# Graph network layer with edge scatter-add, residual update and layer normalisation

A Trainium2 kernel in raw Bass, and a series of changes to it. Each change is traced through the code, then its result is given.

The kernel is written for five engines, with an explicit semaphore behind every wait. A first phase over 50 node blocks multiplies `xT` by the node weights on tensor, adds `nb1` on vector and stores the rows into `table`. A second phase over 98 edge groups gathers source and destination rows on gpsimd, runs the edge network on tensor and scalar, sums repeated sources within each pair of tiles, and adds `q_sum` into `table` by accumulating indirect DMAs, counted by `s_scattered`. A third phase waits for all these additions, then reloads `table` and `x` by blocks, applies SiLU and the output weights, forms twice x plus the update in `y`, and normalises each row into `y_out`. Most working buffers come in pairs, and waits on counts from two blocks or groups earlier guard their reuse.

## The reference

~~~python
import numpy as np
import jax
import jax.numpy as jnp
def _softmax(x, axis=-1):
    return jax.nn.softmax(x, axis=axis)
def _gelu(x):
    return jax.nn.gelu(x, approximate=True)
def _silu(x):
    return jax.nn.silu(x)
def _sigmoid(x):
    return jax.nn.sigmoid(x)
def _layernorm(x, axis=-1, eps=1e-05):
    m = jnp.mean(x, axis=axis, keepdims=True)
    v = jnp.var(x, axis=axis, keepdims=True)
    return (x - m) / jnp.sqrt(v + eps)
def _scatter_add(tgt, idx, src, axis=0):
    return tgt.at[idx].add(src)
def _segment_sum(src, seg, n):
    return jax.ops.segment_sum(src, seg, n)
kernel_name = 'mk_gnn_resnorm_d1_gnn_r32_52b116'
def setup_inputs(seed: int=0):
    np.random.seed(seed)
    _w = jnp.asarray
    def _rec_inputs():
        import jax
        import jax.numpy as jnp
        _gk = jax.random.key(seed)
        x = -0.000202 + 1 * jax.random.normal(jax.random.fold_in(_gk, 1), (50000, 128), jnp.float32)
        src = jax.random.randint(jax.random.fold_in(_gk, 2), (50000,), 0, 50000, jnp.int32)
        dst = jax.random.randint(jax.random.fold_in(_gk, 3), (50000,), 0, 50000, jnp.int32)
        _o = jnp.argsort(dst, stable=True)
        src = src[_o]
        dst = dst[_o]
        edge_attr_16 = 0.000254156 + 0.999948 * jax.random.normal(jax.random.fold_in(_gk, 11), (50000, 16), jnp.float32)
        return (x, src, dst, edge_attr_16)
    x, src, dst, edge_attr_16 = _rec_inputs()
    def _L0_gnn_setup():
        import jax, jax.numpy as jnp
        import numpy as np
        N = 50000
        E = 25000
        D = 128
        DE = 16
        key = jax.random.key(seed)
        ks = jax.random.split(key, 12)
        def lin(k, fan_in, fan_out):
            bound = 1.0 / np.sqrt(fan_in)
            kw, kb = jax.random.split(k)
            W = jax.random.uniform(kw, (fan_in, fan_out), jnp.float32, -bound, bound)
            b = jax.random.uniform(kb, (fan_out,), jnp.float32, -bound, bound)
            return (W, b)
        x = jax.random.normal(ks[0], (N, D), jnp.float32)
        edge_index = jax.random.randint(ks[1], (2, E), 0, N, jnp.int64)
        edge_attr = jax.random.normal(ks[2], (E, DE), jnp.float32)
        eW1, eb1 = lin(ks[3], 2 * D + DE, D)
        eW2, eb2 = lin(ks[4], D, D)
        nW1, nb1 = lin(ks[5], 2 * D, D)
        nW2, nb2 = lin(ks[6], D, D)
        return {'x': x, 'edge_index': edge_index, 'edge_attr': edge_attr, 'eW1': eW1, 'eb1': eb1, 'eW2': eW2, 'eb2': eb2, 'nW1': nW1, 'nb1': nb1, 'nW2': nW2, 'nb2': nb2}
    _L0_gnn_all = _L0_gnn_setup()
    _L0_gnn_in = {k: v for k, v in _L0_gnn_all.items() if k in ('eW1', 'eb1', 'eW2', 'eb2', 'nW1', 'nb1', 'nW2', 'nb2')}
    del _L0_gnn_all
    return {'x': x, 'src': src, 'dst': dst, 'edge_attr_16': edge_attr_16, 'L0_gnn_eW1': _L0_gnn_in['eW1'], 'L0_gnn_eb1': _L0_gnn_in['eb1'], 'L0_gnn_eW2': _L0_gnn_in['eW2'], 'L0_gnn_eb2': _L0_gnn_in['eb2'], 'L0_gnn_nW1': _L0_gnn_in['nW1'], 'L0_gnn_nb1': _L0_gnn_in['nb1'], 'L0_gnn_nW2': _L0_gnn_in['nW2'], 'L0_gnn_nb2': _L0_gnn_in['nb2']}
def reference(x, src, dst, edge_attr_16, L0_gnn_eW1, L0_gnn_eb1, L0_gnn_eW2, L0_gnn_eb2, L0_gnn_nW1, L0_gnn_nb1, L0_gnn_nW2, L0_gnn_nb2):
    import jax
    import jax.numpy as jnp
    def _L0_gnn_ref(x, edge_index, edge_attr, eW1, eb1, eW2, eb2, nW1, nb1, nW2, nb2):
        import jax, jax.numpy as jnp
        import numpy as np
        N = 50000
        E = 25000
        D = 128
        DE = 16
        row, col = (edge_index[0], edge_index[1])
        edge_input = jnp.concatenate([x[row], x[col], edge_attr], axis=-1)
        h = jax.nn.silu(edge_input @ eW1 + eb1)
        m_ij = jax.nn.silu(h @ eW2 + eb2)
        agg = jax.ops.segment_sum(m_ij, row, num_segments=x.shape[0])
        node_input = jnp.concatenate([x, agg], axis=-1)
        update = jax.nn.silu(node_input @ nW1 + nb1) @ nW2 + nb2
        return x + update
    edge_index = jnp.stack([src, dst])
    x = _layernorm(x + _L0_gnn_ref(x, edge_index, edge_attr_16, L0_gnn_eW1, L0_gnn_eb1, L0_gnn_eW2, L0_gnn_eb2, L0_gnn_nW1, L0_gnn_nb1, L0_gnn_nW2, L0_gnn_nb2), axis=-1)
    return x
_drawn_inputs = setup_inputs
def setup_inputs(seed=0):
    import zlib
    import numpy as np
    out = dict(_drawn_inputs(seed))
    spreads = {}
    factors = {'edge_attr_16': 8.0,
     'L0_gnn_eW1': 8.0,
     'L0_gnn_eb1': 23.045,
     'L0_gnn_eW2': 7.953,
     'L0_gnn_eb2': 54.405,
     'L0_gnn_nb1': 8.0,
     'L0_gnn_nb2': 3.605}
    for name, (base, spread) in spreads.items():
        noise = np.random.default_rng([zlib.crc32(name.encode()), seed]).standard_normal(out[name].shape)
        drawn = base * np.exp(spread * noise) if base else spread * noise
        out[name] = jnp.asarray(drawn.astype(out[name].dtype))
    for name, factor in factors.items():
        out[name] = (out[name] * factor).astype(out[name].dtype)
    return out
~~~

## The kernel

This version passes the check below.

~~~python
from contextlib import ExitStack
import concourse.bass as bass
from concourse import mybir
P = 128
D = 128
TILES = 4
GROUP = TILES * P
ROWS = 8
BLOCK = ROWS * P
EPS = 1e-5
F32 = mybir.dt.float32
I32 = mybir.dt.int32
ALU = mybir.AluOpType
ACT = mybir.ActivationFunctionType
def edge_split(E):
    full = E // GROUP
    rest = E - full * GROUP
    return full, TILES - 1, rest // (TILES - 1)
def node_split(N):
    full = N // BLOCK
    rest = N - full * BLOCK
    return full, [(P, 4), ((rest - 4 * P) // 3, 3)]
def gnn_kernel(nc, x, xT, src, gather_idx, attrT, w1s, w1d, w1a, eb1, w2, eb2, nw1a, nb1, nw1b, nw2, nb2, out):
    N = x.shape[0]
    E = src.shape[0]
    DE = attrT.shape[0]
    FULL, LAST_TILES, LAST_P = edge_split(E)
    GROUPS = FULL + 1
    BLOCKS, ENDS = node_split(N)
    SCATTERED_ALL = 16 * (FULL * TILES + LAST_TILES)
    assert FULL % 2 == 1 and BLOCKS % 2 == 0
    assert FULL * GROUP + LAST_TILES * LAST_P == E
    assert BLOCKS * BLOCK + sum(p * r for p, r in ENDS) == N
    table = nc.dram_tensor("table", (N + GROUP, D), F32, kind="Internal").ap()
    with ExitStack() as ctx:
        def sb(name, shape, dt=F32):
            return ctx.enter_context(nc.sbuf_tensor(name, shape, dt))
        def sem(name):
            return ctx.enter_context(nc.semaphore(name))
        psum = [ctx.enter_context(nc.psum_tensor(f"psum{i}", [P, BLOCK], F32)) for i in range(4)]
        w_src, w_dst, w_e2, w_self, w_agg, w_out = (
            sb(n, [P, D]) for n in ("w_src", "w_dst", "w_e2", "w_self", "w_agg", "w_out"))
        w_attr = sb("w_attr", [DE, D])
        b_e1, b_e2 = sb("b_e1", [P, 1]), sb("b_e2", [P, 1])
        b_n1, b_n2 = sb("b_n1", [P, D]), sb("b_n2", [P, D])
        half_n2 = sb("half_n2", [P, D])
        zero = sb("zero", [P, TILES * D])
        ones = sb("ones", [P, P])
        gate_in, gate = sb("gate_in", [1, 1]), sb("gate", [1, 1])
        ident = sb("ident", [P, P])
        earlier = sb("earlier", [P, 2 * P])
        waste_i = sb("waste_i", [P, TILES], I32)
        waste = sb("waste", [P, TILES])
        minus_half = sb("minus_half", [P, ROWS])
        xT_in = [sb(f"xT_in{s}", [P, BLOCK]) for s in range(2)]
        t_new = [sb(f"t_new{s}", [P, BLOCK]) for s in range(2)]
        gidx = [sb(f"gidx{s}", [P, 2 * TILES], I32) for s in range(2)]
        x_src = [sb(f"x_src{s}", [P, TILES * D]) for s in range(2)]
        x_dst = [sb(f"x_dst{s}", [P, TILES * D]) for s in range(2)]
        src_row = [sb(f"src_row{s}", [P, GROUP], I32) for s in range(2)]
        src_col = [sb(f"src_col{s}", [P, TILES], I32) for s in range(2)]
        attr = [sb(f"attr{s}", [DE, GROUP]) for s in range(2)]
        src_f = [sb(f"src_f{s}", [P, TILES]) for s in range(2)]
        xsT = [sb(f"xsT{s}", [P, GROUP]) for s in range(2)]
        xdT = [sb(f"xdT{s}", [P, GROUP]) for s in range(2)]
        hT = [sb(f"hT{s}", [P, GROUP]) for s in range(2)]
        mT = [sb(f"mT{s}", [P, GROUP]) for s in range(2)]
        q = [sb(f"q{s}", [P, GROUP]) for s in range(2)]
        q_sum = [sb(f"q_sum{s}", [P, GROUP]) for s in range(2)]
        same = [sb(f"same{s}", [P, TILES // 2, 3 * P]) for s in range(2)]
        junk = sb("junk", [P, TILES, 2 * P])
        repeats = [sb(f"repeats{s}", [P, TILES]) for s in range(2)]
        to_waste = [sb(f"to_waste{s}", [P, TILES]) for s in range(2)]
        put_off = [sb(f"put_off{s}", [P, TILES]) for s in range(2)]
        sidx = [sb(f"sidx{s}", [P, TILES], I32) for s in range(2)]
        t_in = [sb(f"t_in{s}", [P, BLOCK]) for s in range(2)]
        x_in = [sb(f"x_in{s}", [P, BLOCK]) for s in range(2)]
        uT = [sb(f"uT{s}", [P, BLOCK]) for s in range(2)]
        base = [sb(f"base{s}", [P, BLOCK]) for s in range(2)]
        y = [sb(f"y{s}", [P, BLOCK]) for s in range(2)]
        y_out = [sb(f"y_out{s}", [P, BLOCK]) for s in range(2)]
        stats = [sb(f"stats{s}", [P, ROWS, 6]) for s in range(2)]
        moments = [sb(f"moments{s}", [P, ROWS, 2]) for s in range(2)]
        var_eps = [sb(f"var_eps{s}", [P, ROWS]) for s in range(2)]
        rstd = [sb(f"rstd{s}", [P, ROWS]) for s in range(2)]
        s_weights = sem("s_weights")
        s_zero, s_ones, s_consts, s_waste_i, s_waste = (
            sem("s_zero"), sem("s_ones"), sem("s_consts"), sem("s_waste_i"), sem("s_waste"))
        s_half_n2, s_gate_in, s_gate = sem("s_half_n2"), sem("s_gate_in"), sem("s_gate")
        s_waste_rows = sem("s_waste_rows")
        s_xT_in = [sem(f"s_xT_in{s}") for s in range(2)]
        s_table_mm, s_t_new = sem("s_table_mm"), sem("s_t_new")
        s_t_stored = [sem(f"s_t_stored{s}") for s in range(2)]
        s_gidx = [sem(f"s_gidx{s}") for s in range(2)]
        s_edge_in = [sem(f"s_edge_in{s}") for s in range(2)]
        s_gathered = [sem(f"s_gathered{s}") for s in range(2)]
        s_src_turned, s_dst_turned = sem("s_src_turned"), sem("s_dst_turned")
        s_xsT, s_xdT = sem("s_xsT"), sem("s_xdT")
        s_h_mm, s_hT, s_m_mm, s_mT = sem("s_h_mm"), sem("s_hT"), sem("s_m_mm"), sem("s_mT")
        s_q_mm, s_q, s_sum_mm, s_q_sum = sem("s_q_mm"), sem("s_q"), sem("s_sum_mm"), sem("s_q_sum")
        s_src_f, s_same, s_repeats, s_put_off, s_sidx = (
            sem("s_src_f"), sem("s_same"), sem("s_repeats"), sem("s_put_off"), sem("s_sidx"))
        s_scattered = sem("s_scattered")
        s_node_in = [sem(f"s_node_in{s}") for s in range(2)]
        s_t_turned, s_uT, s_upd_mm, s_base, s_y = sem("s_t_turned"), sem("s_uT"), sem("s_upd_mm"), sem("s_base"), sem("s_y")
        s_stats, s_moments, s_var_eps, s_rstd, s_y_out = (
            sem("s_stats"), sem("s_moments"), sem("s_var_eps"), sem("s_rstd"), sem("s_y_out"))
        s_out = [sem(f"s_out{s}") for s in range(2)]
        WEIGHT_LOADS = 11
        def wait(eng, s, value):
            if not isinstance(value, int) or value > 0:
                eng.wait_ge(s, value)
        def blocks(eng, step):
            def at(b, half, s, shape=(P, ROWS), n0=None):
                step(b, half, s, *shape, b * BLOCK if n0 is None else n0)
            for b in range(2):
                at(b, 0, b)
            with eng.Fori(1, BLOCKS // 2) as k:
                for s in range(2):
                    at(k * 2 + s, k, s)
            n0 = BLOCKS * BLOCK
            for b, shape in enumerate(ENDS, BLOCKS):
                at(b, b // 2, b % 2, shape, n0)
                n0 += shape[0] * shape[1]
        def groups(eng, step):
            for g in range(2):
                step(g, 0, g)
            with eng.Fori(1, FULL // 2 - 1) as k:
                for s in range(2):
                    step(k * 2 + s, k, s)
            for g in range(FULL - 3, GROUPS):
                step(g, g // 2, g % 2)
        def shape_of(g):
            return (LAST_TILES, LAST_P) if isinstance(g, int) and g == FULL else (TILES, P)
        def pairs_of(tiles):
            return [[t for t in (a, a + 1) if t < tiles] for a in range(0, tiles, 2)]
        def rows_of(ap, n0, p, r):
            return ap[bass.ds(n0, p * r), :].rearrange("(p r) d -> p (r d)", p=p)
        def mm_view(g_psum):
            return g_psum[:, 0:GROUP], g_psum[:, GROUP:2 * GROUP]
        p_src, p_dst = mm_view(psum[0])
        p_h, p_m = mm_view(psum[1])
        p_q, p_sum = mm_view(psum[2])
        block = ctx.enter_context(nc.Block())
        @block.sync
        def _(sp):
            for dst_sb, src_dram in ((w_self, nw1a), (w_src, w1s), (w_dst, w1d), (w_attr, w1a), (w_e2, w2),
                                     (w_agg, nw1b), (w_out, nw2)):
                sp.dma_start(dst_sb[:], src_dram).then_inc(s_weights, 16)
            for dst_sb, src_dram in ((b_e1, eb1), (b_e2, eb2)):
                sp.dma_start(dst_sb[:], src_dram.rearrange("(p a) -> p a", a=1)).then_inc(s_weights, 16)
            for dst_sb, src_dram in ((b_n1, nb1), (b_n2, nb2)):
                sp.dma_start(dst_sb[:], src_dram.partition_broadcast(P)).then_inc(s_weights, 16)
            sp.wait_ge(s_zero, 1)
            sp.dma_start(rows_of(table, N, P, TILES), zero[:]).then_inc(s_waste_rows, 16)
            def load_gidx(g, half, s):
                wait(sp, s_gathered[s], half * (2 * TILES * 16))
                sp.dma_start(gidx[s][:], gather_idx[g]).then_inc(s_gidx[s], 16)
            load_gidx(0, 0, 0)
            load_gidx(1, 0, 1)
            def load_xT(b, half, s, p, r, n0):
                wait(sp, s_table_mm, b - 1)
                sp.dma_start(xT_in[s][:, 0:p * r], xT[:, bass.ds(n0, p * r)]).then_inc(s_xT_in[s], 16)
            blocks(sp, load_xT)
            def load_edges(g, half, s):
                tiles, p = shape_of(g)
                n = tiles * p
                wait(sp, s_h_mm, g - 1)
                wait(sp, s_sidx, g - 1)
                e0 = g * GROUP
                sp.dma_start(attr[s][:, 0:n], attrT[:, bass.ds(e0, n)]).then_inc(s_edge_in[s], 16)
                sp.dma_start(src_row[s][:, 0:n], src[bass.ds(e0, n)].partition_broadcast(P)).then_inc(s_edge_in[s], 16)
                sp.dma_start(src_col[s][:], gather_idx[g][:, 0:TILES]).then_inc(s_edge_in[s], 16)
                if not isinstance(g, int) or g + 2 < GROUPS:
                    load_gidx(g + 2, half + 1, s)
            groups(sp, load_edges)
            sp.wait_ge(s_scattered, SCATTERED_ALL)
            def load_nodes(b, half, s, p, r, n0):
                wait(sp, s_t_turned, b - 1)
                wait(sp, s_base, b - 1)
                sp.dma_start(t_in[s][0:p, 0:r * D], rows_of(table, n0, p, r)).then_inc(s_node_in[s], 16)
                sp.dma_start(x_in[s][0:p, 0:r * D], rows_of(x, n0, p, r)).then_inc(s_node_in[s], 16)
            blocks(sp, load_nodes)
            ends = BLOCKS + len(ENDS)
            for s in range(2):
                sp.wait_ge(s_out[s], 16 * ((ends - s + 1) // 2))
        @block.gpsimd
        def _(pool):
            pool.memset(zero[:], 0.0).then_inc(s_zero, 1)
            pool.memset(ones[:], 1.0).then_inc(s_ones, 1)
            pool.memset(earlier[:, 0:P], 1.0).then_inc(s_consts, 1)
            pool.memset(minus_half[:], -0.5).then_inc(s_consts, 1)
            pool.memset(gate_in[:], 0.0).then_inc(s_gate_in, 1)
            pool.iota(waste_i[:], [[P, TILES]], base=N, channel_multiplier=1).then_inc(s_waste_i, 1)
            pool.wait_ge(s_zero, 1)
            pool.wait_ge(s_ones, 1)
            pool.affine_select(out=ident[:], in_=zero[:, 0:P], compare_op=ALU.not_equal, fill=1.0, base=0,
                               pattern=[[-1, P]], channel_multiplier=1).then_inc(s_consts, 1)
            pool.affine_select(out=earlier[:, P:2 * P], in_=ones[:], compare_op=ALU.is_gt, fill=0.0, base=0,
                               pattern=[[-1, P]], channel_multiplier=1).then_inc(s_consts, 1)
            def gather(g, half, s, some):
                tiles, p = shape_of(g)
                for t in some:
                    if t >= tiles:
                        continue
                    for rows, col in ((x_src[s], t), (x_dst[s], TILES + t)):
                        pool.indirect_dma_start(
                            rows[0:p, t * D:(t + 1) * D], None, x[:, :],
                            bass.IndirectOffsetOnAxis(ap=gidx[s][0:p, col:col + 1], axis=0),
                        ).then_inc(s_gathered[s], 16)
            def gather_wait(g, half, s):
                wait(pool, s_gidx[s], (half + 1) * 16)
                wait(pool, s_src_turned, g - 1)
                wait(pool, s_dst_turned, g - 1)
            for g in range(2):
                gather_wait(g, 0, g)
                gather(g, 0, g, range(TILES))
            def table_ready():
                for s in range(2):
                    pool.wait_ge(s_t_stored[s], 16 * (BLOCKS // 2 + 1))
                pool.wait_ge(s_waste_rows, 16)
                pool.wait_ge(s_gate_in, 1)
            def step(g, half, s):
                adds = not (isinstance(g, int) and g == 0)
                more = not isinstance(g, int) or g + 2 < GROUPS
                if isinstance(g, int) and g == 1:
                    table_ready()
                if more:
                    gather_wait(g + 2, half + 1, s)
                if adds:
                    wait(pool, s_sidx, g)
                    wait(pool, s_q_sum, g)
                tiles, p = shape_of(g - 1)
                for n, pair in enumerate(pairs_of(TILES)):
                    if adds:
                        wait(pool, s_scattered, (g - 1) * (TILES * 16) + n * 32)
                        wait(pool, s_gate, (g - 1) * 2 + n)
                        pool.tensor_tensor(gate[:], gate_in[:], gate_in[:], ALU.add).then_inc(s_gate, 1)
                        for t in pair:
                            if t < tiles:
                                pool.indirect_dma_start(
                                    table[:, :], bass.IndirectOffsetOnAxis(ap=sidx[1 - s][0:p, t:t + 1], axis=0),
                                    q_sum[1 - s][0:p, t * D:(t + 1) * D], None, compute_op=ALU.add,
                                ).then_inc(s_scattered, 16)
                    if more:
                        gather(g + 2, half + 1, s, pair)
            groups(pool, step)
            step(GROUPS, GROUPS // 2, GROUPS % 2)
            pool.wait_ge(s_half_n2, 1)
            def node(b, half, s, p, r, n0):
                n = r * D
                wait(pool, s_node_in[s], (half + 1) * 32)
                wait(pool, s_y, b - 1)
                bias = half_n2[0:p, :].unsqueeze(1).to_broadcast([p, r, D])
                v = lambda a: a[0:p, 0:n].rearrange("p (r d) -> p r d", r=r)
                pool.tensor_tensor(v(base[s]), v(x_in[s]), bias, ALU.add).then_inc(s_base, 1)
            def node_rstd(b, half, s, p, r, n0):
                wait(pool, s_var_eps, b + 1)
                wait(pool, s_y_out, b - 1)
                pool.tensor_tensor(rstd[s][0:p, 0:r], var_eps[s][0:p, 0:r], minus_half[0:p, 0:r],
                                   ALU.pow).then_inc(s_rstd, 1)
            def both(*a):
                node(*a)
                node_rstd(*a)
            blocks(pool, both)
        @block.tensor
        def _(pe):
            pe.wait_ge(s_weights, 16 * WEIGHT_LOADS)
            def table_mm(b, half, s, p, r, n0):
                wait(pe, s_xT_in[s], (half + 1) * 16)
                wait(pe, s_t_new, b - 1)
                for j in range(r):
                    last = nc.tensor.matmul(psum[s][0:p, j * D:(j + 1) * D], xT_in[s][:, j * p:(j + 1) * p], w_self[:],
                                            start=True, stop=True)
                last.then_inc(s_table_mm, 1)
            blocks(pe, table_mm)
            pe.wait_ge(s_t_new, BLOCKS + len(ENDS))
            pe.wait_ge(s_consts, 4)
            def turn(g, half, s):
                tiles, p = shape_of(g)
                wait(pe, s_gathered[s], half * (32 * TILES) + 32 * tiles)
                for rows, ps, read, done in ((x_src[s], p_src, s_xsT, s_src_turned), (x_dst[s], p_dst, s_xdT, s_dst_turned)):
                    wait(pe, read, g)
                    for t in range(tiles):
                        last = nc.tensor.transpose(ps[:, t * p:(t + 1) * p], rows[0:p, t * D:(t + 1) * D], ident[0:p, 0:p])
                    last.then_inc(done, 1)
            def h_mm(g, half, s):
                tiles, p = shape_of(g)
                n = tiles * p
                wait(pe, s_edge_in[s], (half + 1) * 48)
                wait(pe, s_hT, g)
                nc.tensor.matmul(p_h[:, 0:n], w_attr[:], attr[s][:, 0:n], start=True, stop=False)
                wait(pe, s_xsT, g + 1)
                nc.tensor.matmul(p_h[:, 0:n], w_src[:], xsT[s][:, 0:n], start=False, stop=False)
                wait(pe, s_xdT, g + 1)
                nc.tensor.matmul(p_h[:, 0:n], w_dst[:], xdT[s][:, 0:n], start=False, stop=True).then_inc(s_h_mm, 1)
            def m_mm(g, half, s):
                tiles, p = shape_of(g)
                n = tiles * p
                wait(pe, s_mT, g)
                wait(pe, s_hT, g + 1)
                nc.tensor.matmul(p_m[:, 0:n], w_e2[:], hT[s][:, 0:n], start=True, stop=True).then_inc(s_m_mm, 1)
            def q_mm(g, half, s):
                tiles, p = shape_of(g)
                wait(pe, s_q, g)
                wait(pe, s_mT, g + 1)
                for t in range(tiles):
                    last = nc.tensor.matmul(p_q[0:p, t * D:(t + 1) * D], mT[s][:, t * p:(t + 1) * p], w_agg[:],
                                            start=True, stop=True)
                last.then_inc(s_q_mm, 1)
            def step(g, half, s):
                first = isinstance(g, int) and g == 0
                h_mm(g, half, s)
                before = half - 1 if s == 0 else half
                if not first:
                    q_mm(g - 1, before, 1 - s)
                m_mm(g, half, s)
                if not isinstance(g, int) or g + 1 < GROUPS:
                    turn(g + 1, half + s, 1 - s)
                if not first:
                    sums(g - 1, before, 1 - s)
            def sums(g, half, s):
                tiles, p = shape_of(g)
                wait(pe, s_q_sum, g)
                wait(pe, s_same, g + 1)
                wait(pe, s_q, g + 1)
                for n, pair in enumerate(pairs_of(tiles)):
                    a = pair[0]
                    o = p_sum[0:p, a * D:(a + 1) * D]
                    last = nc.tensor.matmul(o, same[s][0:p, n, 0:p], q[s][0:p, a * D:(a + 1) * D],
                                            start=True, stop=len(pair) == 1)
                    if len(pair) == 2:
                        qb = q[s][0:p, (a + 1) * D:(a + 2) * D]
                        nc.tensor.matmul(o, same[s][0:p, n, P:P + p], qb, start=False, stop=True)
                        last = nc.tensor.matmul(p_sum[0:p, (a + 1) * D:(a + 2) * D], same[s][0:p, n, P + p:P + 2 * p], qb,
                                                start=True, stop=True)
                last.then_inc(s_sum_mm, 1)
            turn(0, 0, 0)
            groups(pe, step)
            q_mm(FULL, FULL // 2, FULL % 2)
            sums(FULL, FULL // 2, FULL % 2)
            pe.wait_ge(s_q_sum, GROUPS)
            def turn_t(b, half, s, p, r, n0):
                wait(pe, s_node_in[s], (half + 1) * 32)
                wait(pe, s_uT, b - 1)
                for j in range(r):
                    last = nc.tensor.transpose(psum[s][:, j * p:(j + 1) * p], t_in[s][0:p, j * D:(j + 1) * D], ident[0:p, 0:p])
                last.then_inc(s_t_turned, 1)
            def upd_mm(b, half, s, p, r, n0):
                wait(pe, s_uT, b + 1)
                wait(pe, s_y, b - 1)
                for j in range(r):
                    last = nc.tensor.matmul(psum[2 + s][0:p, j * D:(j + 1) * D], uT[s][:, j * p:(j + 1) * p], w_out[:],
                                            start=True, stop=True)
                last.then_inc(s_upd_mm, 1)
            def both(*a):
                turn_t(*a)
                upd_mm(*a)
            blocks(pe, both)
        @block.scalar
        def _(act):
            def store_t(b, half, s, p, r, n0):
                wait(act, s_t_new, b + 1)
                act.dma_start(rows_of(table, n0, p, r), t_new[s][0:p, 0:r * D]).then_inc(s_t_stored[s], 16)
            blocks(act, store_t)
            act.wait_ge(s_weights, 16 * WEIGHT_LOADS)
            def copy_xd(g, half, s):
                tiles, p = shape_of(g)
                n = tiles * p
                wait(act, s_dst_turned, g + 1)
                wait(act, s_h_mm, g - 1)
                nc.scalar.copy(xdT[s][:, 0:n], p_dst[:, 0:n]).then_inc(s_xdT, 1)
            def step(g, half, s):
                tiles, p = shape_of(g)
                n = tiles * p
                wait(act, s_h_mm, g + 1)
                wait(act, s_m_mm, g - 1)
                nc.scalar.activation(hT[s][:, 0:n], p_h[:, 0:n], ACT.Silu, bias=b_e1[:, 0:1]).then_inc(s_hT, 1)
                wait(act, s_m_mm, g + 1)
                wait(act, s_q_mm, g - 1)
                nc.scalar.activation(mT[s][:, 0:n], p_m[:, 0:n], ACT.Silu, bias=b_e2[:, 0:1]).then_inc(s_mT, 1)
                if not isinstance(g, int) or g + 1 < GROUPS:
                    copy_xd(g + 1, half + s, 1 - s)
            copy_xd(0, 0, 0)
            groups(act, step)
            def silu_t(b, half, s, p, r, n0):
                wait(act, s_t_turned, b + 1)
                wait(act, s_upd_mm, b - 1)
                nc.scalar.activation(uT[s][:, 0:p * r], psum[s][:, 0:p * r], ACT.Silu).then_inc(s_uT, 1)
            def store_out(b, half, s, p, r, n0):
                wait(act, s_y_out, b + 1)
                act.dma_start(rows_of(out, n0, p, r), y_out[s][0:p, 0:r * D]).then_inc(s_out[s], 16)
            def both(*a):
                silu_t(*a)
                store_out(*a)
            blocks(act, both)
        @block.vector
        def _(dve):
            dve.wait_ge(s_weights, 16 * WEIGHT_LOADS)
            nc.vector.tensor_scalar(half_n2[:], b_n2[:], 0.5, None, ALU.mult).then_inc(s_half_n2, 1)
            def add_nb1(b, half, s, p, r, n0):
                wait(dve, s_table_mm, b + 1)
                wait(dve, s_t_stored[s], half * 16)
                bias = b_n1[0:p, :].unsqueeze(1).to_broadcast([p, r, D])
                v = lambda a: a[0:p, 0:r * D].rearrange("p (r d) -> p r d", r=r)
                nc.vector.tensor_tensor(v(t_new[s]), v(psum[s]), bias, ALU.add).then_inc(s_t_new, 1)
            blocks(dve, add_nb1)
            dve.wait_ge(s_waste_i, 1)
            nc.vector.tensor_copy(waste[:], waste_i[:]).then_inc(s_waste, 1)
            dve.wait_ge(s_waste, 1)
            dve.wait_ge(s_consts, 4)
            def copy_xs(g, half, s):
                tiles, p = shape_of(g)
                n = tiles * p
                wait(dve, s_src_turned, g + 1)
                wait(dve, s_h_mm, g - 1)
                nc.vector.tensor_copy(xsT[s][:, 0:n], p_src[:, 0:n]).then_inc(s_xsT, 1)
            def copy_q(g, half, s):
                tiles, p = shape_of(g)
                wait(dve, s_q_mm, g + 1)
                wait(dve, s_sum_mm, g - 1)
                nc.vector.tensor_copy(q[s][0:p, 0:tiles * D], p_q[0:p, 0:tiles * D]).then_inc(s_q, 1)
            def copy_sum(g, half, s):
                tiles, p = shape_of(g)
                wait(dve, s_sum_mm, g + 1)
                wait(dve, s_scattered, (g - 1) * (16 * TILES))
                nc.vector.tensor_copy(q_sum[s][0:p, 0:tiles * D], p_sum[0:p, 0:tiles * D]).then_inc(s_q_sum, 1)
            def find_same(g, half, s):
                tiles, p = shape_of(g)
                wait(dve, s_edge_in[s], (half + 1) * 48)
                nc.vector.tensor_copy(src_f[s][0:p, 0:tiles], src_col[s][0:p, 0:tiles]).then_inc(s_src_f, 1)
                wait(dve, s_sum_mm, g - 1)
                dve.wait_ge(s_src_f, g + 1)
                for n, pair in enumerate(pairs_of(tiles)):
                    for i, t in enumerate(pair):
                        o = same[s][0:p, n, i * P:i * P + (i + 1) * p]
                        last = nc.vector.tensor_scalar(o, src_row[s][0:p, pair[0] * p:(t + 1) * p],
                                                       src_f[s][0:p, t:t + 1], None, ALU.is_equal)
                last.then_inc(s_same, 1)
                dve.wait_ge(s_same, g + 1)
                nc.vector.tensor_tensor(to_waste[s][0:p, 0:tiles], waste[0:p, 0:tiles], src_f[s][0:p, 0:tiles],
                                        ALU.subtract)
                for n, pair in enumerate(pairs_of(tiles)):
                    for i, t in enumerate(pair):
                        w = (i + 1) * p
                        last = nc.vector.tensor_tensor_reduce(
                            out=junk[0:p, t, 0:w], in0=same[s][0:p, n, i * P:i * P + w],
                            in1=earlier[0:p, P - i * p:P + p], scale=1.0, scalar=0.0, op0=ALU.mult, op1=ALU.add,
                            accum_out=repeats[s][0:p, t:t + 1])
                last.then_inc(s_repeats, 1)
                dve.wait_ge(s_repeats, g + 1)
                nc.vector.scalar_tensor_tensor(out=put_off[s][0:p, 0:tiles], in0=repeats[s][0:p, 0:tiles], scalar=1.0,
                                               in1=to_waste[s][0:p, 0:tiles], op0=ALU.min, op1=ALU.mult
                                               ).then_inc(s_put_off, 1)
                dve.wait_ge(s_put_off, g + 1)
                wait(dve, s_scattered, (g - 1) * (16 * TILES))
                nc.vector.tensor_tensor(sidx[s][0:p, 0:tiles], put_off[s][0:p, 0:tiles], src_f[s][0:p, 0:tiles],
                                        ALU.add).then_inc(s_sidx, 1)
            def step(g, half, s):
                before = half - 1 if s == 0 else half
                if not (isinstance(g, int) and g == 0):
                    copy_q(g - 1, before, 1 - s)
                if not isinstance(g, int) or g + 1 < GROUPS:
                    copy_xs(g + 1, half + s, 1 - s)
                if not (isinstance(g, int) and g == 0):
                    copy_sum(g - 1, before, 1 - s)
                find_same(g, half, s)
            copy_xs(0, 0, 0)
            groups(dve, step)
            copy_q(FULL, FULL // 2, FULL % 2)
            copy_sum(FULL, FULL // 2, FULL % 2)
            def norm(b, half, s, p, r, n0):
                wait(dve, s_upd_mm, b + 1)
                wait(dve, s_base, b + 1)
                nc.vector.scalar_tensor_tensor(out=y[s][0:p, 0:r * D], in0=base[s][0:p, 0:r * D], scalar=2.0,
                                               in1=psum[2 + s][0:p, 0:r * D], op0=ALU.mult, op1=ALU.add
                                               ).then_inc(s_y, 1)
                dve.wait_ge(s_y, b + 1)
                for j in range(r):
                    last = nc.vector.bn_stats(stats[s][0:p, j, :], y[s][0:p, j * D:(j + 1) * D])
                last.then_inc(s_stats, 1)
                dve.wait_ge(s_half_n2, 1)
                dve.wait_ge(s_stats, b + 1)
                for j in range(r):
                    last = nc.vector.bn_aggr(moments[s][0:p, j, :], stats[s][0:p, j, :])
                last.then_inc(s_moments, 1)
                dve.wait_ge(s_moments, b + 1)
                nc.vector.tensor_scalar(var_eps[s][0:p, 0:r], moments[s][0:p, 0:r, 1], EPS, None, ALU.add
                                        ).then_inc(s_var_eps, 1)
                dve.wait_ge(s_rstd, b + 1)
                wait(dve, s_out[s], half * 16)
                for j in range(r):
                    last = nc.vector.tensor_scalar(y_out[s][0:p, j * D:(j + 1) * D], y[s][0:p, j * D:(j + 1) * D],
                                                   moments[s][0:p, j, 0:1], rstd[s][0:p, j:j + 1],
                                                   ALU.subtract, ALU.mult)
                last.then_inc(s_y_out, 1)
            blocks(dve, norm)
def kernel(**inputs):
    import numpy as np
    import concourse.bacc as bacc
    from concourse.bass_utils import run_bass_kernel_spmd
    a = {k: np.asarray(v) for k, v in inputs.items()}
    x, src, dst = a["x"], a["src"], a["dst"]
    N, E = x.shape[0], src.shape[0]
    full, last_tiles, last_p = edge_split(E)
    def by_partition(idx):
        o = np.zeros((full + 1, P, TILES), idx.dtype)
        o[:full] = idx[:full * GROUP].reshape(full, TILES, P).transpose(0, 2, 1)
        o[full, :last_p, :last_tiles] = idx[full * GROUP:].reshape(last_tiles, last_p).T
        return o
    blocks, ends = node_split(N)
    parts, n0 = [], 0
    for p, r in [(P, ROWS)] * blocks + ends:
        parts.append(x[n0:n0 + p * r].reshape(p, r, D).transpose(2, 1, 0).reshape(D, p * r))
        n0 += p * r
    eW1, nW1 = a["L0_gnn_eW1"], a["L0_gnn_nW1"]
    arrays = {
        "x_d": x, "xT_d": np.concatenate(parts, axis=1), "src_d": src,
        "gather_idx_d": np.concatenate([by_partition(src), by_partition(dst)], axis=2),
        "attrT_d": a["edge_attr_16"].T,
        "w1s_d": eW1[:D], "w1d_d": eW1[D:2 * D], "w1a_d": eW1[2 * D:], "eb1_d": a["L0_gnn_eb1"],
        "w2_d": a["L0_gnn_eW2"], "eb2_d": a["L0_gnn_eb2"],
        "nw1a_d": nW1[:D], "nb1_d": a["L0_gnn_nb1"], "nw1b_d": nW1[D:],
        "nw2_d": a["L0_gnn_nW2"], "nb2_d": a["L0_gnn_nb2"],
    }
    arrays = {k: np.ascontiguousarray(v) for k, v in arrays.items()}
    nc = bacc.Bacc("TRN2", target_bir_lowering=False, num_devices=1)
    args = [nc.dram_tensor(k, v.shape, mybir.dt.from_np(v.dtype), kind="ExternalInput").ap() for k, v in arrays.items()]
    out = nc.dram_tensor("out", (N, D), F32, kind="ExternalOutput").ap()
    gnn_kernel(nc, *args, out)
    r = run_bass_kernel_spmd(nc, [arrays], core_ids=[0])
    return r.results[0]["out"]
~~~

## The check

Each version is built for the chip and then run in the instruction-level simulator with its race detector on. The run must end, and the outputs must be finite and agree with the reference within bounds. A version can fail by a data race (a PSUM bank conflict among them), a semaphore race, a deadlock, NaN or inf, wrong values, a read of memory that it has not written, or a refusal by the build. The simulator fills memory that was never written with NaN and refuses most reads of bytes that still belong to an earlier tile.

## Change 1, to the kernel above

This one passes the check and is taken as given; some later changes start from it.

~~~diff
--- before.py
+++ after.py
@@ -105,8 +105,11 @@
         s_t_turned, s_uT, s_upd_mm, s_base, s_y = sem("s_t_turned"), sem("s_uT"), sem("s_upd_mm"), sem("s_base"), sem("s_y")
         s_stats, s_moments, s_var_eps, s_rstd, s_y_out = (
             sem("s_stats"), sem("s_moments"), sem("s_var_eps"), sem("s_rstd"), sem("s_y_out"))
+        s_shift, s_y_out_act = sem("s_shift"), sem("s_y_out_act")
         s_out = [sem(f"s_out{s}") for s in range(2)]
         WEIGHT_LOADS = 11
+        def dve_rows(r):
+            return (3 * r) // 8
         def wait(eng, s, value):
             if not isinstance(value, int) or value > 0:
                 eng.wait_ge(s, value)
~~~

## Change 2, to the kernel above

~~~diff
--- before.py
+++ after.py
@@ -245,7 +245,6 @@
                     if more:
                         gather(g + 2, half + 1, s, pair)
             groups(pool, step)
-            step(GROUPS, GROUPS // 2, GROUPS % 2)
             pool.wait_ge(s_half_n2, 1)
             def node(b, half, s, p, r, n0):
                 n = r * D
~~~

The change removes the gpsimd block's call of step for GROUPS, which stood between the groups loop and the wait on s_half_n2. Two things are to be checked: whether the remaining calls of step add the q_sum rows of every group, FULL included, into table, and whether s_scattered reaches the SCATTERED_ALL for which the sync block waits.

In the gpsimd block, a `step` for g with `adds` true scatters `q_sum[1 - s]` through `sidx[1 - s]`, the buffers of group g - 1. FULL is 97 and GROUPS is 98, so `groups` calls `step` for 0 and 1, for 2 to 93 in its loop, and for 94 to 97. The last call adds group 96. Group FULL, with three tiles of 112 rows, is copied into `q_sum`, but no remaining line adds it into `table`.

Each scatter adds 16 to `s_scattered`. Groups 0 to 96 give 97 * 4 * 16 = 6208. SCATTERED_ALL is 16 * (97 * 4 + 3) = 6256, so the count stays 48 short.

Sync stops at `sp.wait_ge(s_scattered, SCATTERED_ALL)`, in front of `load_nodes`, which alone increments `s_node_in`. Gpsimd has no scatter left and waits in `node` for `s_node_in[0]` to reach 32 from 0; tensor waits for the same in `turn_t`. Scalar then lacks `s_t_turned` >= 1 and vector `s_upd_mm` >= 1. Sync waits for gpsimd, and gpsimd waits for sync.

Verdict: it deadlocks.

Result: the version deadlocked.

~~~text
DeadlockException: Deadlock detected!
simulate(): machine quiescent with 45 timeline(s) still parked — deadlock:
  core 0 I-1063: parked on DeviceAcquire { device: Engine { engine: PE, component: WAIT_STAGE }, role: OTHER, parts: DeviceParts { mask: 65535, mode: 0 } }
  core 0 I-1063: parked on SemWait { wait: SyncWait { sync_type: semaphore, id: 140, ant_name: Some("s_node_in0"), wait_mode: sem_ge_imm, wait_value: Some(32), wait_reg: None }, receive_overhead_ns: 29 }
  core 0 I-1064: parked on DeviceAcquire { device: Engine { engine: PE, component: WAIT_STAGE }, role: OTHER, parts: DeviceParts { mask: 65535, mode: 0 } }
  core 0 I-1065: parked on DeviceAcquire { device: Engine { engine: PE, component: WAIT_STAGE }, role: OTHER, parts: DeviceParts { mask: 65535, mode: 0 } }
[cut]
~~~

## Change 3, on top of change 1

~~~diff
--- before.py
+++ after.py
@@ -83,6 +83,7 @@
         moments = [sb(f"moments{s}", [P, ROWS, 2]) for s in range(2)]
         var_eps = [sb(f"var_eps{s}", [P, ROWS]) for s in range(2)]
         rstd = [sb(f"rstd{s}", [P, ROWS]) for s in range(2)]
+        shift = [sb(f"shift{s}", [P, ROWS]) for s in range(2)]
         s_weights = sem("s_weights")
         s_zero, s_ones, s_consts, s_waste_i, s_waste = (
             sem("s_zero"), sem("s_ones"), sem("s_consts"), sem("s_waste_i"), sem("s_waste"))
@@ -125,6 +126,22 @@
             for b, shape in enumerate(ENDS, BLOCKS):
                 at(b, b // 2, b % 2, shape, n0)
                 n0 += shape[0] * shape[1]
+        def blocks_staggered(eng, first, second):
+            def shape(b):
+                return (*ENDS[b - BLOCKS], BLOCKS * BLOCK + sum(p * r for p, r in ENDS[:b - BLOCKS])) \
+                    if isinstance(b, int) and b >= BLOCKS else (P, ROWS, b * BLOCK)
+            def step(b, half, s):
+                if not isinstance(b, int) or b + 1 < BLOCKS + len(ENDS):
+                    first(b + 1, half + s, 1 - s, *shape(b + 1))
+                second(b, half, s, *shape(b))
+            first(0, 0, 0, *shape(0))
+            for b in range(2):
+                step(b, 0, b)
+            with eng.Fori(1, BLOCKS // 2 - 1) as k:
+                for s in range(2):
+                    step(k * 2 + s, k, s)
+            for b in range(BLOCKS - 2, BLOCKS + len(ENDS)):
+                step(b, b // 2, b % 2)
         def groups(eng, step):
             for g in range(2):
                 step(g, 0, g)
@@ -260,12 +277,10 @@
             def node_rstd(b, half, s, p, r, n0):
                 wait(pool, s_var_eps, b + 1)
                 wait(pool, s_y_out, b - 1)
+                wait(pool, s_y_out_act, b - 1)
                 pool.tensor_tensor(rstd[s][0:p, 0:r], var_eps[s][0:p, 0:r], minus_half[0:p, 0:r],
                                    ALU.pow).then_inc(s_rstd, 1)
-            def both(*a):
-                node(*a)
-                node_rstd(*a)
-            blocks(pool, both)
+            blocks_staggered(pool, node, node_rstd)
         @block.tensor
         def _(pe):
             pe.wait_ge(s_weights, 16 * WEIGHT_LOADS)
@@ -318,10 +333,10 @@
                 if not first:
                     q_mm(g - 1, before, 1 - s)
                 m_mm(g, half, s)
+                if not first:
+                    sums(g - 1, before, 1 - s)
                 if not isinstance(g, int) or g + 1 < GROUPS:
                     turn(g + 1, half + s, 1 - s)
-                if not first:
-                    sums(g - 1, before, 1 - s)
             def sums(g, half, s):
                 tiles, p = shape_of(g)
                 wait(pe, s_q_sum, g)
@@ -356,10 +371,7 @@
                     last = nc.tensor.matmul(psum[2 + s][0:p, j * D:(j + 1) * D], uT[s][:, j * p:(j + 1) * p], w_out[:],
                                             start=True, stop=True)
                 last.then_inc(s_upd_mm, 1)
-            def both(*a):
-                turn_t(*a)
-                upd_mm(*a)
-            blocks(pe, both)
+            blocks_staggered(pe, turn_t, upd_mm)
         @block.scalar
         def _(act):
             def store_t(b, half, s, p, r, n0):
@@ -463,18 +475,19 @@
                 before = half - 1 if s == 0 else half
                 if not (isinstance(g, int) and g == 0):
                     copy_q(g - 1, before, 1 - s)
+                    copy_sum(g - 1, before, 1 - s)
+                find_same(g, half, s)
                 if not isinstance(g, int) or g + 1 < GROUPS:
                     copy_xs(g + 1, half + s, 1 - s)
-                if not (isinstance(g, int) and g == 0):
-                    copy_sum(g - 1, before, 1 - s)
-                find_same(g, half, s)
             copy_xs(0, 0, 0)
             groups(dve, step)
             copy_q(FULL, FULL // 2, FULL % 2)
             copy_sum(FULL, FULL // 2, FULL % 2)
-            def norm(b, half, s, p, r, n0):
+            def moments_of(b, half, s, p, r, n0):
                 wait(dve, s_upd_mm, b + 1)
                 wait(dve, s_base, b + 1)
+                wait(dve, s_y_out, b - 1)
+                wait(dve, s_y_out_act, b - 1)
                 nc.vector.scalar_tensor_tensor(out=y[s][0:p, 0:r * D], in0=base[s][0:p, 0:r * D], scalar=2.0,
                                                in1=psum[2 + s][0:p, 0:r * D], op0=ALU.mult, op1=ALU.add
                                                ).then_inc(s_y, 1)
@@ -490,14 +503,17 @@
                 dve.wait_ge(s_moments, b + 1)
                 nc.vector.tensor_scalar(var_eps[s][0:p, 0:r], moments[s][0:p, 0:r, 1], EPS, None, ALU.add
                                         ).then_inc(s_var_eps, 1)
+            def normalise(b, half, s, p, r, n0):
                 dve.wait_ge(s_rstd, b + 1)
+                nc.vector.scalar_tensor_tensor(out=shift[s][0:p, 0:r], in0=moments[s][0:p, 0:r, 0], scalar=-1.0,
+                                               in1=rstd[s][0:p, 0:r], op0=ALU.mult, op1=ALU.mult).then_inc(s_shift, 1)
                 wait(dve, s_out[s], half * 16)
-                for j in range(r):
+                for j in range(dve_rows(r)):
                     last = nc.vector.tensor_scalar(y_out[s][0:p, j * D:(j + 1) * D], y[s][0:p, j * D:(j + 1) * D],
                                                    moments[s][0:p, j, 0:1], rstd[s][0:p, j:j + 1],
                                                    ALU.subtract, ALU.mult)
                 last.then_inc(s_y_out, 1)
-            blocks(dve, norm)
+            blocks_staggered(dve, moments_of, normalise)
 def kernel(**inputs):
     import numpy as np
     import concourse.bacc as bacc
~~~

The change staggers the node phase on gpsimd, tensor and vector, moves sums and copy_xs within the edge phase, adds shift, and limits the vector normalisation to dve_rows(r) rows. Two things are to be checked: whether s_y_out_act reaches each value for which node_rstd and moments_of wait, and whether all r row segments of y_out are written before store_out stores them.

`s_y_out_act` stands in two waits, in `node_rstd` and `moments_of`, each for b - 1, and no line increments it. `wait` skips values up to 0, so both first ask for 1 at block 2, where neither could be met. `normalise` writes 3 of 8 rows, since `dve_rows(8)` is 3, while `store_out` still stores `y_out[s][0:p, 0:r * D]`; five row segments would be stored unwritten.

Both faults lie behind an earlier stop, at block 1. Scalar still runs `both`: `silu_t` of block 0 brings `s_uT` to 1, then `store_out` of block 0 waits for `s_y_out` >= 1, ahead of `silu_t` of block 1.

That increment belongs to `normalise` of block 0, which vector issues after `moments_of` of block 1. The latter waits for `s_upd_mm` >= 2, and only block 0 has supplied 1. Tensor's `upd_mm` of block 1 waits for `s_uT` >= 2, which the held `silu_t` would supply. Tensor waits for scalar, scalar for vector, vector for tensor, before any output store or block 2 wait on `s_y_out_act`.

Verdict: it deadlocks.

Result: the version deadlocked.

~~~text
DeadlockException: Deadlock detected!
simulate(): machine quiescent with 38 timeline(s) still parked — deadlock:
  Core 0: PE waits for ACT, ACT waits for DVE, DVE waits for PE.
  The program has branches, so an instruction said to be still to come may never run.
  Core 0: PE is stuck at I-1139 (Matmult, kernel.py:371): s_uT (Sem143) is 1 and must be >= 2. ACT I-1390 (Activation, kernel.py:404) would add 1, but comes 1 instru
~~~

## Change 4, on top of change 1

~~~diff
--- before.py
+++ after.py
@@ -83,6 +83,7 @@
         moments = [sb(f"moments{s}", [P, ROWS, 2]) for s in range(2)]
         var_eps = [sb(f"var_eps{s}", [P, ROWS]) for s in range(2)]
         rstd = [sb(f"rstd{s}", [P, ROWS]) for s in range(2)]
+        shift = [sb(f"shift{s}", [P, ROWS]) for s in range(2)]
         s_weights = sem("s_weights")
         s_zero, s_ones, s_consts, s_waste_i, s_waste = (
             sem("s_zero"), sem("s_ones"), sem("s_consts"), sem("s_waste_i"), sem("s_waste"))
@@ -125,6 +126,22 @@
             for b, shape in enumerate(ENDS, BLOCKS):
                 at(b, b // 2, b % 2, shape, n0)
                 n0 += shape[0] * shape[1]
+        def blocks_staggered(eng, first, second):
+            def shape(b):
+                return (*ENDS[b - BLOCKS], BLOCKS * BLOCK + sum(p * r for p, r in ENDS[:b - BLOCKS])) \
+                    if isinstance(b, int) and b >= BLOCKS else (P, ROWS, b * BLOCK)
+            def step(b, half, s):
+                if not isinstance(b, int) or b + 1 < BLOCKS + len(ENDS):
+                    first(b + 1, half + s, 1 - s, *shape(b + 1))
+                second(b, half, s, *shape(b))
+            first(0, 0, 0, *shape(0))
+            for b in range(2):
+                step(b, 0, b)
+            with eng.Fori(1, BLOCKS // 2 - 1) as k:
+                for s in range(2):
+                    step(k * 2 + s, k, s)
+            for b in range(BLOCKS - 2, BLOCKS + len(ENDS)):
+                step(b, b // 2, b % 2)
         def groups(eng, step):
             for g in range(2):
                 step(g, 0, g)
@@ -260,12 +277,10 @@
             def node_rstd(b, half, s, p, r, n0):
                 wait(pool, s_var_eps, b + 1)
                 wait(pool, s_y_out, b - 1)
+                wait(pool, s_y_out_act, b - 1)
                 pool.tensor_tensor(rstd[s][0:p, 0:r], var_eps[s][0:p, 0:r], minus_half[0:p, 0:r],
                                    ALU.pow).then_inc(s_rstd, 1)
-            def both(*a):
-                node(*a)
-                node_rstd(*a)
-            blocks(pool, both)
+            blocks_staggered(pool, node, node_rstd)
         @block.tensor
         def _(pe):
             pe.wait_ge(s_weights, 16 * WEIGHT_LOADS)
@@ -318,10 +333,10 @@
                 if not first:
                     q_mm(g - 1, before, 1 - s)
                 m_mm(g, half, s)
+                if not first:
+                    sums(g - 1, before, 1 - s)
                 if not isinstance(g, int) or g + 1 < GROUPS:
                     turn(g + 1, half + s, 1 - s)
-                if not first:
-                    sums(g - 1, before, 1 - s)
             def sums(g, half, s):
                 tiles, p = shape_of(g)
                 wait(pe, s_q_sum, g)
@@ -356,10 +371,7 @@
                     last = nc.tensor.matmul(psum[2 + s][0:p, j * D:(j + 1) * D], uT[s][:, j * p:(j + 1) * p], w_out[:],
                                             start=True, stop=True)
                 last.then_inc(s_upd_mm, 1)
-            def both(*a):
-                turn_t(*a)
-                upd_mm(*a)
-            blocks(pe, both)
+            blocks_staggered(pe, turn_t, upd_mm)
         @block.scalar
         def _(act):
             def store_t(b, half, s, p, r, n0):
@@ -390,13 +402,17 @@
                 wait(act, s_t_turned, b + 1)
                 wait(act, s_upd_mm, b - 1)
                 nc.scalar.activation(uT[s][:, 0:p * r], psum[s][:, 0:p * r], ACT.Silu).then_inc(s_uT, 1)
-            def store_out(b, half, s, p, r, n0):
+            def scale_out(b, half, s, p, r, n0):
+                wait(act, s_shift, b + 1)
+                wait(act, s_out[s], half * 16)
+                for j in range(dve_rows(r), r):
+                    last = nc.scalar.activation(y_out[s][0:p, j * D:(j + 1) * D], y[s][0:p, j * D:(j + 1) * D],
+                                                ACT.Identity, bias=shift[s][0:p, j:j + 1], scale=rstd[s][0:p, j:j + 1])
+                last.then_inc(s_y_out_act, 1)
+                wait(act, s_y_out_act, b + 1)
                 wait(act, s_y_out, b + 1)
                 act.dma_start(rows_of(out, n0, p, r), y_out[s][0:p, 0:r * D]).then_inc(s_out[s], 16)
-            def both(*a):
-                silu_t(*a)
-                store_out(*a)
-            blocks(act, both)
+            blocks_staggered(act, silu_t, scale_out)
         @block.vector
         def _(dve):
             dve.wait_ge(s_weights, 16 * WEIGHT_LOADS)
@@ -463,18 +479,19 @@
                 before = half - 1 if s == 0 else half
                 if not (isinstance(g, int) and g == 0):
                     copy_q(g - 1, before, 1 - s)
+                    copy_sum(g - 1, before, 1 - s)
+                find_same(g, half, s)
                 if not isinstance(g, int) or g + 1 < GROUPS:
                     copy_xs(g + 1, half + s, 1 - s)
-                if not (isinstance(g, int) and g == 0):
-                    copy_sum(g - 1, before, 1 - s)
-                find_same(g, half, s)
             copy_xs(0, 0, 0)
             groups(dve, step)
             copy_q(FULL, FULL // 2, FULL % 2)
             copy_sum(FULL, FULL // 2, FULL % 2)
-            def norm(b, half, s, p, r, n0):
+            def moments_of(b, half, s, p, r, n0):
                 wait(dve, s_upd_mm, b + 1)
                 wait(dve, s_base, b + 1)
+                wait(dve, s_y_out, b - 1)
+                wait(dve, s_y_out_act, b - 1)
                 nc.vector.scalar_tensor_tensor(out=y[s][0:p, 0:r * D], in0=base[s][0:p, 0:r * D], scalar=2.0,
                                                in1=psum[2 + s][0:p, 0:r * D], op0=ALU.mult, op1=ALU.add
                                                ).then_inc(s_y, 1)
@@ -490,14 +507,17 @@
                 dve.wait_ge(s_moments, b + 1)
                 nc.vector.tensor_scalar(var_eps[s][0:p, 0:r], moments[s][0:p, 0:r, 1], EPS, None, ALU.add
                                         ).then_inc(s_var_eps, 1)
+            def normalise(b, half, s, p, r, n0):
                 dve.wait_ge(s_rstd, b + 1)
+                nc.vector.scalar_tensor_tensor(out=shift[s][0:p, 0:r], in0=moments[s][0:p, 0:r, 0], scalar=-1.0,
+                                               in1=rstd[s][0:p, 0:r], op0=ALU.mult, op1=ALU.mult).then_inc(s_shift, 1)
                 wait(dve, s_out[s], half * 16)
-                for j in range(r):
+                for j in range(dve_rows(r)):
                     last = nc.vector.tensor_scalar(y_out[s][0:p, j * D:(j + 1) * D], y[s][0:p, j * D:(j + 1) * D],
                                                    moments[s][0:p, j, 0:1], rstd[s][0:p, j:j + 1],
                                                    ALU.subtract, ALU.mult)
                 last.then_inc(s_y_out, 1)
-            blocks(dve, norm)
+            blocks_staggered(dve, moments_of, normalise)
 def kernel(**inputs):
     import numpy as np
     import concourse.bacc as bacc
~~~

The change staggers the node phase on four engines, splits the output normalisation between vector and scalar, and reorders the edge steps on tensor and vector. Two things are to be checked: whether the waits under blocks_staggered and the new edge order can all be met without a cycle, and whether y, rstd and shift keep their values until normalise and scale_out have read them.

In the edge phase `sums(g - 1)` waits for `s_q` from `copy_q(g - 1)` and `s_same` from `find_same(g - 1)`; neither needs `turn(g + 1)`, which tensor now issues later. `copy_sum(g - 1)` then follows, and `copy_xs(g + 1)` comes last on vector, as its `turn` does on tensor. In the node phase `moments_of` for b + 1 needs `upd_mm` for b + 1, which needs `silu_t` for b + 1. Scalar issues that before `scale_out` for b, so nothing here needs `normalise` for b. The waits of `moments_of` for b + 1 on `s_y_out` and `s_y_out_act` ask for b, supplied by block b - 1. Its `s_base` comes from `node` for b + 1, which gpsimd issues before `node_rstd` for b and which waits for `s_node_in` and for `s_y` >= b, supplied by `moments_of` for b - 1. Every chain leads to earlier work.

`moments_of` for b + 2 rewrites `y[s]`, and `node_rstd` for b + 2 rewrites `rstd[s]`, only once both semaphores reach b + 1. The last rows of `normalise` and `scale_out` for b raise them, on queues that the Trainium skill's PSUM page calls strict FIFO. `shift[s]` is rewritten after the same vector wait. Vector writes 3, 1 or 1 rows and scalar the other 5, 3 or 2; the store waits for both. With `shift` equal to minus the mean times `rstd`, scalar's `rstd` times y plus `shift` is the same value as vector's y minus the mean, times `rstd`.

Verdict: it passes the check.

Result: the version passed the check.
